# First raw-Bass version of a fused layer: layernorm, an S4 convolution and an int4-dequantised SwiGLU accumulated onto the residual

A Trainium2 kernel in raw Bass, reviewed for correctness before it was run.

## The reference

~~~python
import numpy as np
import jax
import jax.numpy as jnp
def _softmax(x, axis=-1):
    return jax.nn.softmax(x, axis=axis)
def _gelu(x):
    return jax.nn.gelu(x, approximate=True)
def _silu(x):
    return jax.nn.silu(x)
def _sigmoid(x):
    return jax.nn.sigmoid(x)
def _layernorm(x, axis=-1, eps=1e-05):
    m = jnp.mean(x, axis=axis, keepdims=True)
    v = jnp.var(x, axis=axis, keepdims=True)
    return (x - m) / jnp.sqrt(v + eps)
def _scatter_add(tgt, idx, src, axis=0):
    return tgt.at[idx].add(src)
def _segment_sum(src, seg, n):
    return jax.ops.segment_sum(src, seg, n)
kernel_name = 'mk_prb_d1_jaxref_r4_ea2a1b'
def setup_inputs(seed: int=0):
    np.random.seed(seed)
    _w = jnp.asarray
    def _L0_attn_setup():
        import jax, jax.numpy as jnp
        import numpy as np
        N_STATE = 64
        SEQ_L = 1024
        BATCH, HCH = (16, 128)
        DT_MIN, DT_MAX = (0.001, 0.1)
        def _make_DPLR_HiPPO(N):
            P = np.sqrt(1 + 2 * np.arange(N))
            A = P[:, None] * P[None, :]
            A = np.tril(A) - np.diag(np.arange(N))
            nhippo = -A
            p = 0.5 * np.sqrt(2 * np.arange(1, N + 1) + 1.0)
            q = 2 * p
            S = nhippo + p[:, None] * q[None, :]
            Lambda, V = np.linalg.eig(S)
            Vc = V.conj().T
            p_t = Vc @ p
            q_t = Vc @ q.conj()
            return (Lambda, p_t, q_t, Vc)
        def _ri(z):
            return np.stack([z.real, z.imag], axis=-1).astype(np.float32)
        def _cplx(x_ri):
            return x_ri[..., 0] + 1j * x_ri[..., 1]
        def _s4_kernel(Lambda, p, q, B, Ct, step, L):
            Omega = jnp.exp(-2j * jnp.pi * (jnp.arange(L) / L))
            g = 2.0 / step * ((1.0 - Omega) / (1.0 + Omega))
            c = 2.0 / (1.0 + Omega)
            denom = g[:, None] - Lambda[None, :]
            cauchy = lambda v: (v[None, :] / denom).sum(-1)
            k00 = cauchy(Ct.conj() * B)
            k01 = cauchy(Ct.conj() * p)
            k10 = cauchy(q.conj() * B)
            k11 = cauchy(q.conj() * p)
            at_roots = c * (k00 - k01 * (1.0 / (1.0 + k11)) * k10)
            return jnp.fft.ifft(at_roots, L).real
        key = jax.random.key(seed)
        k_u, k_ct, k_b, k_d, k_ls = jax.random.split(key, 5)
        Lambda, p, q, Vc = _make_DPLR_HiPPO(N_STATE)
        u = jax.random.normal(k_u, (BATCH, HCH, SEQ_L), dtype=jnp.float32)
        Ct_ri = jax.random.normal(k_ct, (1, N_STATE, 2), dtype=jnp.float32) / np.sqrt(N_STATE)
        Bp = jax.random.normal(k_b, (N_STATE, 1), dtype=jnp.float32) / np.sqrt(N_STATE)
        D = jax.random.uniform(k_d, (1,), dtype=jnp.float32)
        log_step = jax.random.uniform(k_ls, (1,), dtype=jnp.float32, minval=np.log(DT_MIN), maxval=np.log(DT_MAX))
        return {'u': u, 'Lambda_ri': jnp.asarray(_ri(Lambda)), 'p_ri': jnp.asarray(_ri(p)), 'q_ri': jnp.asarray(_ri(q)), 'Vc_ri': jnp.asarray(_ri(Vc)), 'Ct_ri': Ct_ri, 'Bp': Bp, 'D': D, 'log_step': log_step}
    _L0_attn_in = _L0_attn_setup()
    def _L0_ffn_setup():
        import jax, jax.numpy as jnp
        import numpy as np
        GROUP = 64
        def dequantize(W_q, scale, zero):
            out, half = W_q.shape
            hi = W_q >> 4 & 15
            lo = W_q & 15
            w = jnp.stack([hi, lo], axis=-1).reshape(out, half * 2).astype(scale.dtype)
            w = w.reshape(out, -1, GROUP)
            w = (w - zero[:, :, None]) * scale[:, :, None]
            return w.reshape(out, half * 2)
        key = jax.random.key(seed)
        ks = jax.random.split(key, 10)
        hidden, inter = (1024, 2752)
        B, S = (4, 256)
        x = jax.random.normal(ks[0], (B, S, hidden), dtype=jnp.float32)
        gate_Wq = jax.random.randint(ks[1], (inter, hidden // 2), 0, 64, dtype=jnp.int32)
        up_Wq = jax.random.randint(ks[2], (inter, hidden // 2), 0, 64, dtype=jnp.int32)
        down_Wq = jax.random.randint(ks[3], (hidden, inter // 2), 0, 64, dtype=jnp.int32)
        gate_scale = jax.random.uniform(ks[4], (inter, hidden // GROUP)) * 0.01 + 0.0001
        gate_zero = jax.random.uniform(ks[5], (inter, hidden // GROUP)) * 15.0
        up_scale = jax.random.uniform(ks[6], (inter, hidden // GROUP)) * 0.01 + 0.0001
        up_zero = jax.random.uniform(ks[7], (inter, hidden // GROUP)) * 15.0
        down_scale = jax.random.uniform(ks[8], (hidden, inter // GROUP)) * 0.01 + 0.0001
        down_zero = jax.random.uniform(ks[9], (hidden, inter // GROUP)) * 15.0
        return {'x': x, 'gate_Wq': gate_Wq, 'up_Wq': up_Wq, 'down_Wq': down_Wq, 'gate_scale': gate_scale, 'gate_zero': gate_zero, 'up_scale': up_scale, 'up_zero': up_zero, 'down_scale': down_scale, 'down_zero': down_zero}
    _L0_ffn_in = _L0_ffn_setup()
    _d = {'L0_attn_u': _L0_attn_in['u'], 'L0_attn_Lambda_ri': _L0_attn_in['Lambda_ri'], 'L0_attn_p_ri': _L0_attn_in['p_ri'], 'L0_attn_q_ri': _L0_attn_in['q_ri'], 'L0_attn_Vc_ri': _L0_attn_in['Vc_ri'], 'L0_attn_Ct_ri': _L0_attn_in['Ct_ri'], 'L0_attn_Bp': _L0_attn_in['Bp'], 'L0_attn_D': _L0_attn_in['D'], 'L0_attn_log_step': _L0_attn_in['log_step'], 'L0_ffn_gate_Wq': _L0_ffn_in['gate_Wq'], 'L0_ffn_up_Wq': _L0_ffn_in['up_Wq'], 'L0_ffn_down_Wq': _L0_ffn_in['down_Wq'], 'L0_ffn_gate_scale': _L0_ffn_in['gate_scale'], 'L0_ffn_gate_zero': _L0_ffn_in['gate_zero'], 'L0_ffn_up_scale': _L0_ffn_in['up_scale'], 'L0_ffn_up_zero': _L0_ffn_in['up_zero'], 'L0_ffn_down_scale': _L0_ffn_in['down_scale'], 'L0_ffn_down_zero': _L0_ffn_in['down_zero']}
    _x0 = _d['L0_attn_u']
    _d['L0_attn_u'] = jax.random.normal(jax.random.fold_in(jax.random.key(seed), 1), (1, 2048, 1024), dtype=_x0.dtype)
    del _x0
    return _d
def reference(L0_attn_u, L0_attn_Lambda_ri, L0_attn_p_ri, L0_attn_q_ri, L0_attn_Vc_ri, L0_attn_Ct_ri, L0_attn_Bp, L0_attn_D, L0_attn_log_step, L0_ffn_gate_Wq, L0_ffn_up_Wq, L0_ffn_down_Wq, L0_ffn_gate_scale, L0_ffn_gate_zero, L0_ffn_up_scale, L0_ffn_up_zero, L0_ffn_down_scale, L0_ffn_down_zero):
    def _L0_attn_ref(u, Lambda_ri, p_ri, q_ri, Vc_ri, Ct_ri, Bp, D, log_step):
        import jax, jax.numpy as jnp
        import numpy as np
        N_STATE = 64
        SEQ_L = 1024
        BATCH, HCH = (16, 128)
        DT_MIN, DT_MAX = (0.001, 0.1)
        def _make_DPLR_HiPPO(N):
            P = np.sqrt(1 + 2 * np.arange(N))
            A = P[:, None] * P[None, :]
            A = np.tril(A) - np.diag(np.arange(N))
            nhippo = -A
            p = 0.5 * np.sqrt(2 * np.arange(1, N + 1) + 1.0)
            q = 2 * p
            S = nhippo + p[:, None] * q[None, :]
            Lambda, V = np.linalg.eig(S)
            Vc = V.conj().T
            p_t = Vc @ p
            q_t = Vc @ q.conj()
            return (Lambda, p_t, q_t, Vc)
        def _ri(z):
            return np.stack([z.real, z.imag], axis=-1).astype(np.float32)
        def _cplx(x_ri):
            return x_ri[..., 0] + 1j * x_ri[..., 1]
        def _s4_kernel(Lambda, p, q, B, Ct, step, L):
            Omega = jnp.exp(-2j * jnp.pi * (jnp.arange(L) / L))
            g = 2.0 / step * ((1.0 - Omega) / (1.0 + Omega))
            c = 2.0 / (1.0 + Omega)
            denom = g[:, None] - Lambda[None, :]
            cauchy = lambda v: (v[None, :] / denom).sum(-1)
            k00 = cauchy(Ct.conj() * B)
            k01 = cauchy(Ct.conj() * p)
            k10 = cauchy(q.conj() * B)
            k11 = cauchy(q.conj() * p)
            at_roots = c * (k00 - k01 * (1.0 / (1.0 + k11)) * k10)
            return jnp.fft.ifft(at_roots, L).real
        L = u.shape[-1]
        Lambda = _cplx(Lambda_ri)
        p = _cplx(p_ri)
        q = _cplx(q_ri)
        Vc = _cplx(Vc_ri)
        Ct = _cplx(Ct_ri).reshape(-1)
        B = (Vc @ Bp.astype(Vc.dtype)).reshape(-1)
        step = jnp.exp(log_step)[0]
        K = _s4_kernel(Lambda, p, q, B, Ct, step, L).astype(u.dtype)
        n = 2 * L
        y = jnp.fft.irfft(jnp.fft.rfft(u, n=n) * jnp.fft.rfft(K, n=n), n=n)[..., :L]
        return y + D[0] * u
    def _L0_ffn_ref(x, gate_Wq, up_Wq, down_Wq, gate_scale, gate_zero, up_scale, up_zero, down_scale, down_zero):
        import jax, jax.numpy as jnp
        import numpy as np
        GROUP = 64
        def dequantize(W_q, scale, zero):
            out, half = W_q.shape
            hi = W_q >> 4 & 15
            lo = W_q & 15
            w = jnp.stack([hi, lo], axis=-1).reshape(out, half * 2).astype(scale.dtype)
            w = w.reshape(out, -1, GROUP)
            w = (w - zero[:, :, None]) * scale[:, :, None]
            return w.reshape(out, half * 2)
        Wg = dequantize(gate_Wq, gate_scale, gate_zero)
        Wu = dequantize(up_Wq, up_scale, up_zero)
        Wd = dequantize(down_Wq, down_scale, down_zero)
        g = jnp.einsum('bsh,ih->bsi', x, Wg)
        u = jnp.einsum('bsh,ih->bsi', x, Wu)
        h = jax.nn.silu(g) * u
        return jnp.einsum('bsi,hi->bsh', h, Wd)
    x = L0_attn_u
    xn = _layernorm(x, axis=-1)
    x = x + _L0_attn_ref(xn, L0_attn_Lambda_ri, L0_attn_p_ri, L0_attn_q_ri, L0_attn_Vc_ri, L0_attn_Ct_ri, L0_attn_Bp, L0_attn_D, L0_attn_log_step) + _L0_ffn_ref(xn, L0_ffn_gate_Wq, L0_ffn_up_Wq, L0_ffn_down_Wq, L0_ffn_gate_scale, L0_ffn_gate_zero, L0_ffn_up_scale, L0_ffn_up_zero, L0_ffn_down_scale, L0_ffn_down_zero)
    return x
_drawn_inputs = setup_inputs
def setup_inputs(seed=0):
    import zlib
    import numpy as np
    out = dict(_drawn_inputs(seed))
    spreads = {}
    factors = {'L0_attn_Lambda_ri': 8.0,
     'L0_attn_p_ri': 8.0,
     'L0_attn_q_ri': 8.0,
     'L0_attn_Vc_ri': 8.0,
     'L0_attn_Ct_ri': 8.0,
     'L0_attn_Bp': 8.0}
    for name, (base, spread) in spreads.items():
        noise = np.random.default_rng([zlib.crc32(name.encode()), seed]).standard_normal(out[name].shape)
        drawn = base * np.exp(spread * noise) if base else spread * noise
        out[name] = jnp.asarray(drawn.astype(out[name].dtype))
    for name, factor in factors.items():
        out[name] = (out[name] * factor).astype(out[name].dtype)
    return out
~~~

## The kernel

A first version; none has passed the check yet.

The kernel normalises x, transposes it on TensorE and keeps it as an fp16 high/low pair. It then streams int4 gate, up and down weights in ten groups of 256 hidden units plus a 192-unit tail, dequantising them on VectorE and splitting them on ScalarE and GpSimd. During the tail group it builds the S4 kernel with a Cauchy sum, a 128 x 8 inverse DFT and a Toeplitz strip laid out through DRAM. The convolution then reuses the transposed x and adds into the same resident accumulator. All synchronisation is by hand with monotonic semaphores, and groups 1 to 8 run in four loop trips of two groups.

~~~python
import numpy as np
import concourse.bass as bass
from concourse import mybir
from contextlib import ExitStack
S, H, I, NS = 2048, 1024, 2752, 64
P = 128
GROUP = 64
CH = 2 * P
NG = I // CH
TAIL = (I - NG * CH) // 2
SB = 512
NB = S // SB
KC = H // P
NT = S // P
SLAB = 512
L = H
M8 = L // P
XS, WS, KS = 2.0 ** 10, 2.0 ** 12, 2.0 ** 12
EPS = 1e-5
def s4_plus_int4_swiglu(nc, x_d, raw_gate, raw_up, raw_down, sz_gate, sz_up, sz_down,
                        tail_gate, tail_up, tail_down, tsz_gate, tsz_up, tsz_down,
                        lam_d, p_d, q_d, vc_d, ct_d, bp_d, d_d, ls_d,
                        ident_d, flip_d, angle_d, small_d, dft_d, twiddle_d, out_d):
    f32, f16, i32 = mybir.dt.float32, mybir.dt.float16, mybir.dt.int32
    ALU, ACT, AX = mybir.AluOpType, mybir.ActivationFunctionType, mybir.AxisListType
    ctx = ExitStack()
    with ctx:
        def sb(name, shape, dt=f32):
            return ctx.enter_context(nc.sbuf_tensor(name, shape, dt))
        def sem(name):
            return ctx.enter_context(nc.semaphore(name))
        acc = sb("acc", [P, NT, H])
        xh = sb("xh", [P, KC, S], f16)
        xl = sb("xl", [P, KC, S], f16)
        w_gu = [sb(f"w_gu{i}", [P, 2, 2, KC, CH], f16) for i in range(2)]
        w_dn = sb("w_dn", [P, 2, 2, H], f16)
        hh = sb("hh", [P, 2, 2, SB], f16)
        hl = sb("hl", [P, 2, 2, SB], f16)
        sil = sb("sil", [P, 2, SB])
        hf = sb("hf", [P, 2, SB])
        raw = sb("raw", [P, 2, SLAB], i32)
        sz = sb("sz", [P, 2, 2 * SLAB])
        wf = sb("wf", [P, 2, 2 * SLAB])
        ident = sb("ident", [P, P])
        stats = sb("stats", [P, 2, 2, 6])
        mv = sb("mv", [P, NT, 2])
        negm = sb("negm", [P, NT])
        vs = sb("vs", [P, NT])
        rstd = sb("rstd", [P, NT])
        half = sb("half", [P, 1])
        par = sb("par", [P, 5, 2])
        vcb = sb("vcb", [P, NS, 2])
        bpb = sb("bpb", [P, NS])
        vw = sb("vw", [P, 8])
        sc = sb("sc", [P, 8])
        d_sb = sb("d_sb", [1, 1])
        cs8 = sb("cs8", [P, 2, M8])
        e = sb("e", [P, 24, M8])
        kcol = sb("kcol", [P, M8])
        zrow = sb("zrow", [1, 2 * P])
        xn = w_gu[1][:, :, :, :, :].rearrange("p a b k c -> p (a b k c)").bitcast(f32)[:, 0:2 * H]\
            .rearrange("p (j h) -> p j h", j=2)
        s4w = w_gu[1][:, :, :, :, :].rearrange("p a b k c -> p (a b k c)").bitcast(f32)\
            .rearrange("p (j h) -> p j h", j=4)
        strip = w_gu[1][:, 0, :, :, :].rearrange("p b k c -> p b (k c)")\
            .rearrange("p b (n t) -> p b n t", n=2)
        angle = sz
        kshift = wf
        dft = raw[:, 0, 0:2 * P].bitcast(f32).rearrange("p (j a) -> p j a", j=2)
        flip = raw[:, 0, 2 * P:3 * P].bitcast(f32)
        twiddle = raw[:, 1, 0:P].bitcast(f32)
        krow = raw[0:M8, 1, P:2 * P].bitcast(f32)
        pg = [ctx.enter_context(nc.psum_tensor(f"pg{i}", [P, SB], f32)) for i in range(2)]
        pu = [ctx.enter_context(nc.psum_tensor(f"pu{i}", [P, SB], f32)) for i in range(2)]
        po = [ctx.enter_context(nc.psum_tensor(f"po{i}", [P, SB], f32)) for i in range(4)]
        kpad = nc.dram_tensor("kpad", [CH + L], f32, kind="Internal").ap()
        x_in = [sem(f"x_in{j}") for j in range(NT)]
        slab_in = [sem(f"slab_in{j}") for j in range(2)]
        ident_in, par_in, tab_in, kpad_out, kshift_in, out_done = \
            (sem(n) for n in ("ident_in", "par_in", "tab_in", "kpad_out", "kshift_in", "out_done"))
        consts, stat_done, rstd_done, xn_done, xt_done, xhi_done, xlo_done = \
            (sem(n) for n in ("consts", "stat_done", "rstd_done", "xn_done", "xt_done", "xhi_done", "xlo_done"))
        gate_done, up_done, down_done, silu_done, hf_done, hhi_done, hlo_done, acc_done = \
            (sem(n) for n in ("gate_done", "up_done", "down_done", "silu_done", "hf_done", "hhi_done",
                              "hlo_done", "acc_done"))
        wprep_done, whi_done, wlo_done, dve_order = \
            (sem(n) for n in ("wprep_done", "whi_done", "wlo_done", "dve_order"))
        dve_order_loop = sem("dve_order_loop")
        step_done, cauchy_done, s4_read, dft_done, krow_done, kzero_done, kt_done = \
            (sem(n) for n in ("step_done", "cauchy_done", "s4_read", "dft_done", "krow_done",
                              "kzero_done", "kt_done"))
        resolvent_done, roots_done, kcol_done, flip_done, shi_done, slo_done = \
            (sem(n) for n in ("resolvent_done", "roots_done", "kcol_done", "flip_done", "shi_done", "slo_done"))
        conv_done, conv_added, pool_order = (sem(n) for n in ("conv_done", "conv_added", "pool_order"))
        def rows(tail):
            return TAIL if tail else P
        def words(k, tail):
            return 2 * (2 * TAIL) if tail and k < 4 else SLAB
        def raw_view(slot, k, tail):
            n = rows(tail) if k >= 4 else P
            return raw[0:n, slot, 0:words(k, tail)]
        def sz_view(slot, k, tail):
            n = rows(tail) if k >= 4 else P
            w = words(k, tail)
            if k >= 4:
                v = sz[0:n, slot, 0:2 * w].rearrange("p (z w) -> p z w", z=2)
                return [v[:, z:z + 1, :].broadcast_to((n, 2, w)) for z in range(2)]
            v = sz[0:n, slot, 0:2 * w].rearrange("p (c z w) -> p c z w", c=2, z=2)
            return [v[:, None, :, z, :].broadcast_to((n, 2, 2, w // 2)) for z in range(2)]
        def wf_view(slot, k, tail, dt=f32):
            n = rows(tail) if k >= 4 else P
            w = words(k, tail)
            v = wf[0:n, slot, 0:2 * w]
            v = v.bitcast(dt) if dt != f32 else v
            if k >= 4:
                return v.rearrange("p (a w) -> p a w", a=2)
            return v.rearrange("p (a c w) -> p a c w", a=2, c=2)
        def w_flat(slot, k, tail):
            n = rows(tail) if k >= 4 else P
            w = words(k, tail)
            if k >= 4:
                return wf[0:n, slot, 0:2 * w].rearrange("p (a w) -> p a w", a=2)
            return wf[0:n, slot, 0:2 * w].rearrange("p (c w) -> p c w", c=4)
        def w_dest(parity, k, part, tail):
            if k >= 4:
                return w_dn[0:rows(tail), part, :, (k - 4) * SLAB:(k - 3) * SLAB]
            return w_gu[parity][:, k // 2, part, 4 * (k % 2):4 * (k % 2) + 4, 0:2 * rows(tail)]
        X_LATER = (range(4, 8), range(8, NT))
        LOOP = (1, NG - 1)
        block = ctx.enter_context(nc.Block())
        @block.sync
        def _(sp):
            def load_slab(g, k, tail=False, free=True):
                slot = k % 2
                if free:
                    sp.wait_ge(wprep_done, 6 * g + k - 1)
                n = rows(tail) if k >= 4 else P
                w = words(k, tail)
                q = (n + 31) // 32
                if tail:
                    r = (tail_gate, tail_up, tail_down)[k // 2]
                    z = (tsz_gate, tsz_up, tsz_down)[k // 2]
                    r = r[:, (k % 2) * w:(k % 2 + 1) * w]
                    z = z[:, (k % 2) * 2 * w:(k % 2 + 1) * 2 * w]
                else:
                    r = (raw_gate, raw_up, raw_down)[k // 2]
                    z = (sz_gate, sz_up, sz_down)[k // 2]
                    r = r[bass.ds(g, 1), :, (k % 2) * w:(k % 2 + 1) * w].rearrange("g p w -> (g p) w")
                    z = z[bass.ds(g, 1), :, (k % 2) * 2 * w:(k % 2 + 1) * 2 * w].rearrange("g q w -> (g q) w")
                sp.dma_start(raw[0:n, slot, 0:w], r).then_inc(slab_in[slot], 16)
                sp.dma_start(sz[0:n, slot, 0:2 * w], z[:, None, :].broadcast_to((q, 32, 2 * w)))\
                    .then_inc(slab_in[slot], 16)
            for k in range(6):
                load_slab(0, k, free=k >= 2)
            for k in range(6):
                load_slab(1, k)
            with sp.Fori(0, (LOOP[1] - LOOP[0]) // 2) as it:
                for half_turn in range(2):
                    for k in range(6):
                        load_slab(2 * it + (LOOP[0] + half_turn + 1), k)
            for k in range(6):
                load_slab(NG, k, tail=True)
            sp.wait_ge(wprep_done, 6 * NG + 6)
            for j in range(2):
                sp.dma_start(angle[:, j, :], angle_d[j:j + 1, :].broadcast_to((P, L))).then_inc(tab_in, 16)
            sp.dma_start(dft, dft_d).then_inc(tab_in, 16)
            sp.dma_start(flip, flip_d).then_inc(tab_in, 16)
            sp.dma_start(twiddle, twiddle_d).then_inc(tab_in, 16)
            sp.dma_start(cs8[:, :, :], small_d).then_inc(tab_in, 16)
            sp.wait_ge(kzero_done, 1)
            sp.dma_start(kpad[0:CH][None, :], zrow[0:1, :]).then_inc(kpad_out, 16)
            sp.wait_ge(krow_done, 1)
            sp.dma_start(kpad[CH:CH + L].rearrange("(b a) -> b a", b=M8), krow).then_inc(kpad_out, 16)
            sp.wait_ge(kpad_out, 32)
            for n in range(2):
                src = bass.AP(kpad.tensor, 2 - n, [[2, P], [1, L]])
                sp.dma_start(kshift[:, n, :], src).then_inc(kshift_in, 16)
            for st in range(NT):
                sp.wait_ge(conv_added, 2 * st + 2)
                sp.dma_start(out_d[st * P:(st + 1) * P, :], acc[:, st, :]).then_inc(out_done, 16)
            sp.wait_ge(out_done, 16 * NT)
        @block.gpsimd
        def _(pool):
            pool.memset(half[:, :], -0.5).then_inc(pool_order, 1)
            pool.memset(zrow[:, :], 0.0).then_inc(kzero_done, 1)
            pool.memset(sc[:, 7:8], float(np.e)).then_inc(pool_order, 1)
            pool.wait_ge(pool_order, 2)
            def normalize(j):
                pool.wait_ge(stat_done, j + 1)
                pool.tensor_tensor(rstd[:, j:j + 1], vs[:, j:j + 1], half[:, :], ALU.pow).then_inc(rstd_done, 1)
                pool.wait_ge(rstd_done, j + 1)
                if j >= 2:
                    pool.wait_ge(xt_done, 2 * j - 2)
                pool.tensor_scalar(xn[:, j % 2, :], acc[:, j, :], negm[:, j:j + 1], rstd[:, j:j + 1],
                                   ALU.add, ALU.mult).then_inc(xn_done, 1)
            def w_low(g, k, parity, tail=False):
                pool.wait_ge(whi_done, 6 * g + k + 1)
                pool.tensor_tensor(w_dest(parity, k, 1, tail), w_flat(k % 2, k, tail), w_dest(parity, k, 0, tail),
                                   ALU.subtract).then_inc(wlo_done, 1)
            def h_low(g, b, t, tail=False):
                n = rows(tail)
                pool.wait_ge(hhi_done, 8 * g + 2 * b + t + 1)
                pool.tensor_tensor(hl[0:n, b % 2, t, :], hf[0:n, t, :], hh[0:n, b % 2, t, :],
                                   ALU.subtract).then_inc(hlo_done, 1)
            def group(g, parity, first=False, tail=False, next_tail=False):
                for b in range(NB):
                    if first and b < 2:
                        for j in X_LATER[b]:
                            normalize(j)
                    h_low(g, b, 0, tail)
                    if not tail:
                        if b == 1:
                            w_low(g + 1, 0, 1 - parity, next_tail)
                        if b == 3:
                            w_low(g + 1, 3, 1 - parity, next_tail)
                    h_low(g, b, 1, tail)
                    if not tail and b == 2:
                        w_low(g + 1, 1, 1 - parity, next_tail)
                        w_low(g + 1, 2, 1 - parity, next_tail)
                    if b == 0:
                        w_low(g, 4, parity, tail)
                        w_low(g, 5, parity, tail)
            for k in range(2):
                w_low(0, k, 0)
            for j in range(4):
                normalize(j)
            for k in range(2, 4):
                w_low(0, k, 0)
            group(0, 0, first=True)
            pool.wait_ge(par_in, 16 * 13)
            pool.tensor_tensor(sc[:, 1:2], sc[:, 7:8], sc[:, 0:1], ALU.pow).then_inc(step_done, 1)
            with pool.Fori(0, (LOOP[1] - LOOP[0]) // 2) as it:
                for half_turn in range(2):
                    group(2 * it + (LOOP[0] + half_turn), (LOOP[0] + half_turn) % 2)
            group(NG - 1, (NG - 1) % 2, next_tail=True)
            group(NG, NG % 2, tail=True)
        @block.scalar
        def _(act):
            act.dma_start(ident[:, :], ident_d).then_inc(ident_in, 16)
            for j in range(NT):
                act.dma_start(acc[:, j, :], x_d[j * P:(j + 1) * P, :]).then_inc(x_in[j], 16)
            for h2 in range(2):
                for i, src in enumerate((lam_d, p_d, q_d, ct_d)):
                    act.dma_start(par[h2 * NS:(h2 + 1) * NS, i, :], src).then_inc(par_in, 16)
                act.dma_start(vcb[h2 * NS:(h2 + 1) * NS, :, :], vc_d).then_inc(par_in, 16)
            act.dma_start(bpb[:, :], bp_d.rearrange("n a -> a n").broadcast_to((P, NS))).then_inc(par_in, 16)
            act.dma_start(sc[:, 0:1], ls_d[:, None].broadcast_to((P, 1))).then_inc(par_in, 16)
            act.dma_start(d_sb[:, :], d_d[:, None]).then_inc(par_in, 16)
            def x_high(j):
                for hf2 in range(2):
                    act.wait_ge(xt_done, 2 * j + hf2 + 1)
                    act.activation(xh[:, 4 * hf2:4 * hf2 + 4, j * P:(j + 1) * P],
                                   po[2 * (j % 2) + hf2][:, :].rearrange("p (k s) -> p k s", k=4),
                                   ACT.Copy).then_inc(xhi_done, 1)
            def w_high(g, k, parity, tail=False, first=False):
                act.wait_ge(wprep_done, 6 * g + k + 1)
                if not first:
                    if k < 4:
                        act.wait_ge(up_done, 8 * g - 8)
                    else:
                        act.wait_ge(down_done, 32 * g)
                act.activation(w_dest(parity, k, 0, tail), w_flat(k % 2, k, tail), ACT.Copy)\
                    .then_inc(whi_done, 1)
            def silu(g, b, t, first, tail):
                n = rows(tail)
                idx = 8 * g + 2 * b + t
                act.wait_ge(gate_done, idx + 1)
                if not (first and b == 0):
                    act.wait_ge(hf_done, idx - 1)
                act.activation(sil[0:n, t, :], pg[t][0:n, :], ACT.Silu, scale=1.0 / (XS * WS))\
                    .then_inc(silu_done, 1)
            def h_high(g, b, t, first, tail):
                n = rows(tail)
                act.wait_ge(hf_done, 8 * g + 2 * b + t + 1)
                if not (first and b < 2):
                    act.wait_ge(down_done, 32 * g + 8 * b - 8)
                act.activation(hh[0:n, b % 2, t, :], hf[0:n, t, :], ACT.Copy).then_inc(hhi_done, 1)
            def group(g, parity, first=False, tail=False, next_tail=False):
                for b in range(NB):
                    if first and b < 2:
                        for j in X_LATER[b]:
                            x_high(j)
                    silu(g, b, 0, first, tail)
                    h_high(g, b, 0, first, tail)
                    if not tail:
                        if b == 1:
                            if first:
                                act.wait_ge(xt_done, 2 * NT)
                            w_high(g + 1, 0, 1 - parity, next_tail)
                        if b == 3:
                            w_high(g + 1, 3, 1 - parity, next_tail)
                    silu(g, b, 1, first, tail)
                    h_high(g, b, 1, first, tail)
                    if not tail and b == 2:
                        w_high(g + 1, 1, 1 - parity, next_tail)
                        w_high(g + 1, 2, 1 - parity, next_tail)
                    if b == 0:
                        w_high(g, 4, parity, tail, first)
                        w_high(g, 5, parity, tail, first)
            for k in range(2):
                w_high(0, k, 0, first=True)
            for j in range(4):
                x_high(j)
            for k in range(2, 4):
                w_high(0, k, 0, first=True)
            group(0, 0, first=True)
            with act.Fori(0, (LOOP[1] - LOOP[0]) // 2) as it:
                for half_turn in range(2):
                    group(2 * it + (LOOP[0] + half_turn), (LOOP[0] + half_turn) % 2)
            group(NG - 1, (NG - 1) % 2, next_tail=True)
            group(NG, NG % 2, tail=True)
            for n in range(2):
                for c in range(2):
                    act.wait_ge(flip_done, 2 * n + c + 1)
                    act.activation(strip[:, 0, n, c * SB:(c + 1) * SB], (pg, pu)[n][c][:, :], ACT.Copy,
                                   scale=KS).then_inc(shi_done, 1)
        @block.tensor
        def _(pe):
            pe.wait_ge(ident_in, 16)
            def x_transpose(j):
                pe.wait_ge(xn_done, j + 1)
                for hf2 in range(2):
                    if j >= 2:
                        pe.wait_ge(xlo_done, 2 * j + hf2 - 3)
                    for kk in range(4):
                        first_h = 2 * P * (2 * hf2 + kk % 2) + kk // 2
                        last = pe.transpose(po[2 * (j % 2) + hf2][:, kk * P:(kk + 1) * P],
                                            xn[:, j % 2, first_h:first_h + 2 * P - 1:2], ident[:, :])
                    last.then_inc(xt_done, 1)
            def project(g, b, t, mat, parity, first, tail):
                n = rows(tail)
                idx = 8 * g + 2 * b + t
                bank = (pg, pu)[mat][t]
                if not (first and b == 0):
                    pe.wait_ge((silu_done, hf_done)[mat], idx - 1)
                w = w_gu[parity]
                toks = slice(b * SB, (b + 1) * SB)
                for k in range(KC):
                    for wp, xp in ((0, xh), (0, xl), (1, xh)):
                        last = pe.matmul(bank[0:n, :], w[:, mat, wp, k, t * n:(t + 1) * n], xp[:, k, toks],
                                         start=(k == 0 and wp == 0 and xp is xh), stop=(k == KC - 1 and wp == 1))
                last.then_inc((gate_done, up_done)[mat], 1)
            def down(g, b, tail=False, first=False):
                n = rows(tail)
                pe.wait_ge(hlo_done, 8 * g + 2 * b + 2)
                for d in range(8):
                    st, hd = d // 2, d % 2
                    if not (first and b == 0 and d < 4):
                        pe.wait_ge(acc_done, 32 * g + 8 * b + d - 3)
                    for t in range(2):
                        for hp, wp in ((hh, 0), (hh, 1), (hl, 0)):
                            last = pe.matmul(po[d % 4][:, :], hp[0:n, b % 2, t, st * P:(st + 1) * P],
                                             w_dn[0:n, wp, t, hd * SB:(hd + 1) * SB],
                                             start=(t == 0 and wp == 0 and hp is hh),
                                             stop=(t == 1 and hp is hl))
                    last.then_inc(down_done, 1)
            def group(g, parity, first=False, tail=False, between=None):
                for b in range(NB):
                    if first:
                        pe.wait_ge(xlo_done, 8 * b + 8)
                    for t in range(2):
                        for mat in range(2):
                            if b == 0 and t == 0:
                                pe.wait_ge(wlo_done, 6 * g + 2 + 2 * mat)
                            if tail and b >= 2 and t == 0 and mat == 0:
                                pe.wait_ge(s4_read, b - 1)
                            project(g, b, t, mat, parity, first, tail)
                    if first and b < 2:
                        for j in X_LATER[b]:
                            x_transpose(j)
                    if between:
                        between(b)
                    if b == 0 and not first:
                        down(g - 1, NB - 1)
                    if b == 1:
                        pe.wait_ge(wlo_done, 6 * g + 6)
                        if first:
                            pe.wait_ge(xlo_done, 2 * NT)
                    if b >= 1:
                        down(g, b - 1, tail, first)
            def s4_steps(b):
                if b == 1:
                    pe.wait_ge(resolvent_done, 1)
                    pe.wait_ge(silu_done, 8 * NG + 3)
                    for m in range(M8):
                        last = pe.matmul(pg[0][:, 8 * m:8 * m + 8], s4w[:, 2, m:L:M8], vw[:, :],
                                         start=True, stop=True)
                    last.then_inc(cauchy_done, 1)
                if b == 2:
                    pe.wait_ge(roots_done, 1)
                    pe.wait_ge(silu_done, 8 * NG + 5)
                    pe.matmul(pg[0][:, 0:2 * M8], dft[:, 0, :], e[:, 1:3, :], start=True, stop=False)
                    pe.matmul(pg[0][:, 0:2 * M8], dft[:, 1, :], e[:, 0:2, :], start=False, stop=True)\
                        .then_inc(dft_done, 1)
                if b == 3:
                    pe.wait_ge(kcol_done, 1)
                    pe.wait_ge(silu_done, 8 * NG + 7)
                    pe.transpose(pg[0][0:M8, 0:P], kcol[:, :], ident[:, :]).then_inc(kt_done, 1)
            for j in range(4):
                x_transpose(j)
            group(0, 0, first=True)
            with pe.Fori(0, (LOOP[1] - LOOP[0]) // 2) as it:
                for half_turn in range(2):
                    group(2 * it + (LOOP[0] + half_turn), (LOOP[0] + half_turn) % 2)
            group(NG - 1, (NG - 1) % 2)
            group(NG, NG % 2, tail=True, between=s4_steps)
            pe.wait_ge(kshift_in, 32)
            pe.wait_ge(hf_done, 8 * NG + 8)
            pe.wait_ge(krow_done, 1)
            for n in range(2):
                for c in range(2):
                    pe.matmul((pg, pu)[n][c][:, :], flip, kshift[:, n, c * SB:(c + 1) * SB],
                              start=True, stop=True).then_inc(flip_done, 1)
            down(NG, NB - 1, True)
            pe.wait_ge(slo_done, 4)
            for st in range(NT):
                for c in range(2):
                    d = 2 * st + c
                    pe.wait_ge(acc_done, 32 * (NG + 1) - 3 + min(d, 3))
                    if d >= 4:
                        pe.wait_ge(conv_added, d - 3)
                    chunks = [k for k in range(KC) if 2 * P * (2 * (k // 4) + k % 2) < (c + 1) * SB]
                    for k in chunks:
                        h0, nib = 2 * P * (2 * (k // 4) + k % 2), (k // 2) % 2
                        t0 = max(c * SB, h0)
                        for xp, sp_ in ((xh, 0), (xh, 1), (xl, 0)):
                            last = pe.matmul(po[d % 4][:, t0 - c * SB:SB], xp[:, k, st * P:(st + 1) * P],
                                             strip[:, sp_, nib, t0 - h0:(c + 1) * SB - h0],
                                             start=(k == 0 and xp is xh and sp_ == 0),
                                             stop=(k == chunks[-1] and xp is xl))
                    last.then_inc(conv_done, 1)
        @block.vector
        def _(dve):
            chain = [0]
            def link(ins):
                chain[0] += 1
                ins.then_inc(dve_order, 1)
                dve.wait_ge(dve_order, chain[0])
            def x_stats(j):
                dve.wait_ge(x_in[j], 16)
                for c in range(2):
                    last = dve.bn_stats(stats[:, j % 2, c, :], acc[:, j, c * SB:(c + 1) * SB])
                link(last)
                link(dve.bn_aggr(mv[:, j, :], stats[:, j % 2, :, :].rearrange("p c s -> p (c s)")))
                link(dve.tensor_scalar(negm[:, j:j + 1], mv[:, j, 0:1], -1.0, None, ALU.mult))
                dve.tensor_scalar(vs[:, j:j + 1], mv[:, j, 1:2], XS ** -2, EPS * XS ** -2, ALU.mult, ALU.add)\
                    .then_inc(stat_done, 1)
            def x_low(j):
                for hf2 in range(2):
                    dst = (slice(None), slice(4 * hf2, 4 * hf2 + 4), slice(j * P, (j + 1) * P))
                    dve.wait_ge(xhi_done, 2 * j + hf2 + 1)
                    dve.tensor_tensor(xl[dst], po[2 * (j % 2) + hf2][:, :].rearrange("p (k s) -> p k s", k=4),
                                      xh[dst], ALU.subtract).then_inc(xlo_done, 1)
            def w_prep(g, k, tail=False, free=True):
                slot, n = k % 2, 6 * g + k
                dve.wait_ge(slab_in[slot], 32 * 3 * g + 32 * (k // 2 + 1))
                if free:
                    dve.wait_ge(wlo_done, n - 1)
                q = wf_view(slot, k, tail, i32)
                w = wf_view(slot, k, tail)
                r = raw_view(slot, k, tail)
                if k < 4:
                    r = r.rearrange("p (c w) -> p c w", c=2)
                scale, zero = sz_view(slot, k, tail)
                dve.tensor_scalar(q[:, 0], r, 4, 15, ALU.arith_shift_right, ALU.bitwise_and)
                dve.tensor_scalar(q[:, 1], r, 15, None, ALU.bitwise_and).then_inc(dve_order_loop, 1)
                dve.wait_ge(dve_order_loop, 2 * n + 1)
                dve.tensor_tensor(w, q, zero, ALU.subtract).then_inc(dve_order_loop, 1)
                dve.wait_ge(dve_order_loop, 2 * n + 2)
                for nib in range(2):
                    last = dve.scalar_tensor_tensor(out=w[:, nib], in0=w[:, nib], scalar=WS, in1=scale[:, nib],
                                                    op0=ALU.mult, op1=ALU.mult)
                last.then_inc(wprep_done, 1)
            def h_mult(g, b, t, first, tail):
                n = rows(tail)
                idx = 8 * g + 2 * b + t
                dve.wait_ge(up_done, idx + 1)
                dve.wait_ge(silu_done, idx + 1)
                if not (first and b == 0):
                    dve.wait_ge(hlo_done, idx - 1)
                dve.scalar_tensor_tensor(out=hf[0:n, t, :], in0=pu[t][0:n, :], scalar=1.0 / (XS * WS),
                                         in1=sil[0:n, t, :], op0=ALU.mult, op1=ALU.mult).then_inc(hf_done, 1)
            def accumulate(g, b):
                for d in range(8):
                    part = acc[:, 4 * b + d // 2, (d % 2) * SB:(d % 2 + 1) * SB]
                    dve.wait_ge(down_done, 32 * g + 8 * b + d + 1)
                    dve.scalar_tensor_tensor(out=part, in0=po[d % 4][:, :], scalar=1.0 / WS, in1=part,
                                             op0=ALU.mult, op1=ALU.add).then_inc(acc_done, 1)
            def resolvent():
                dve.wait_ge(par_in, 16 * 13)
                dve.wait_ge(step_done, 1)
                dve.wait_ge(tab_in, 16 * 6)
                t3 = e[:, 0:16, :].rearrange("p a m -> p (a m)").rearrange("p (r n) -> p r n", r=2)
                link(dve.tensor_tensor(t3, vcb[:, :, :].rearrange("p n r -> p r n"),
                                       bpb[:, None, :].broadcast_to((P, 2, NS)), ALU.mult))
                link(dve.tensor_reduce(par[:, 4, :], t3, AX.X, ALU.add))
                ar = e[:, 16, 0:2]
                ai = e[:, 16, 2:4]
                br = e[:, 16, 4:6]
                bi = e[:, 16, 6:8]
                for dst, src in ((ar, (3, 2)), (br, (4, 1))):
                    for j in range(2):
                        dve.tensor_copy(dst[:, j:j + 1], par[:, src[j], 0:1])
                for dst, src in ((ai, (3, 2)), (bi, (4, 1))):
                    for j in range(2):
                        last = dve.tensor_copy(dst[:, j:j + 1], par[:, src[j], 1:2])
                link(last)
                def outer(a, b_):
                    return a[:, :, None].broadcast_to((P, 2, 2)), b_[:, None, :].broadcast_to((P, 2, 2))
                m = [e[:, 17 + j // 2, 4 * (j % 2):4 * (j % 2) + 4].rearrange("p (a b) -> p a b", a=2)
                     for j in range(4)]
                for o, (a, b_) in zip(m, ((ar, br), (ai, bi), (ar, bi), (ai, br))):
                    i0, i1 = outer(a, b_)
                    last = dve.tensor_tensor(o, i0, i1, ALU.mult)
                link(last)
                v = [e[:, 19, 4 * j:4 * j + 4].rearrange("p (a b) -> p a b", a=2) for j in range(2)]
                dve.tensor_tensor(v[0], m[0], m[1], ALU.add)
                link(dve.tensor_tensor(v[1], m[2], m[3], ALU.subtract))
                dve.tensor_copy(vw[0:NS, :], e[0:NS, 19, :])
                dve.tensor_scalar(vw[NS:P, 0:4], e[NS:P, 19, 4:8], -1.0, None, ALU.mult)
                dve.tensor_copy(vw[NS:P, 4:8], e[NS:P, 19, 0:4])
                link(dve.reciprocal(sc[:, 2:3], sc[:, 1:2]))
                link(dve.tensor_scalar(sc[:, 2:3], sc[:, 2:3], 2.0, None, ALU.mult))
                dve.tensor_scalar(sc[:, 3:5], par[:, 0, :], -1.0, None, ALU.mult)
                dve.tensor_scalar(sc[0:NS, 5:6], par[0:NS, 0, 0:1], -1.0, None, ALU.mult)
                dve.tensor_copy(sc[NS:P, 5:6], par[NS:P, 0, 1:2])
                dve.memset(sc[0:NS, 6:7], 0.0)
                link(dve.tensor_scalar(sc[NS:P, 6:7], sc[NS:P, 2:3], -1.0, None, ALU.mult))
                dve.wait_ge(up_done, 8 * NG)
                re, im, res = s4w[:, 0, :], s4w[:, 1, :], s4w[:, 2, :]
                dve.tensor_scalar(re, angle[:, 0, :], sc[:, 3:4], None, ALU.mult)
                dve.tensor_scalar(im, angle[:, 1, :], sc[:, 2:3], None, ALU.mult)
                link(dve.tensor_scalar(res, angle[:, 0, :], sc[:, 5:6], None, ALU.mult))
                dve.scalar_tensor_tensor(out=im, in0=angle[:, 0, :], scalar=sc[:, 4:5], in1=im,
                                         op0=ALU.mult, op1=ALU.add)
                link(dve.scalar_tensor_tensor(out=res, in0=angle[:, 1, :], scalar=sc[:, 6:7], in1=res,
                                              op0=ALU.mult, op1=ALU.add))
                dve.tensor_tensor(re, re, re, ALU.mult)
                link(dve.tensor_tensor(im, im, im, ALU.mult))
                link(dve.tensor_tensor(re, re, im, ALU.add))
                link(dve.reciprocal(re, re))
                dve.tensor_tensor(res, res, re, ALU.mult).then_inc(resolvent_done, 1)
            def cauchy_sums():
                dve.wait_ge(cauchy_done, 1)
                sums = pg[0][:, 0:8 * M8].rearrange("p (m j) -> p j m", j=8)
                dve.tensor_copy(e[:, 3:11, :], sums).then_inc(s4_read, 1)
            def roots():
                dve.wait_ge(s4_read, 1)
                r00, r01, r10, r11, i00, i01, i10, i11 = (e[:, 3 + j, :] for j in range(8))
                co, si = cs8[:, 0, :], cs8[:, 1, :]
                t = [e[:, 11 + j, :] for j in range(13)]
                mul, add, sub = ALU.mult, ALU.add, ALU.subtract
                dve.tensor_tensor(t[0], r01, r10, mul)
                dve.tensor_tensor(t[1], i01, i10, mul)
                dve.tensor_tensor(t[2], r01, i10, mul)
                dve.tensor_tensor(t[3], i01, r10, mul)
                dve.tensor_tensor(t[4], co, r11, mul)
                link(dve.tensor_tensor(t[5], co, i11, mul))
                dve.tensor_tensor(t[0], t[0], t[1], sub)
                dve.tensor_tensor(t[2], t[2], t[3], add)
                link(dve.tensor_scalar(t[4], t[4], 1.0, None, add))
                dve.tensor_tensor(t[6], t[4], t[4], mul)
                link(dve.tensor_tensor(t[7], t[5], t[5], mul))
                link(dve.tensor_tensor(t[6], t[6], t[7], add))
                link(dve.reciprocal(t[6], t[6]))
                link(dve.tensor_tensor(t[6], t[6], co, mul))
                dve.tensor_tensor(t[8], t[0], t[4], mul)
                dve.tensor_tensor(t[9], t[2], t[5], mul)
                dve.tensor_tensor(t[10], t[2], t[4], mul)
                link(dve.tensor_tensor(t[11], t[0], t[5], mul))
                dve.tensor_tensor(t[8], t[8], t[9], add)
                link(dve.tensor_tensor(t[10], t[10], t[11], sub))
                dve.tensor_tensor(t[8], t[8], t[6], mul)
                link(dve.tensor_tensor(t[10], t[10], t[6], mul))
                dve.tensor_tensor(t[8], r00, t[8], sub)
                link(dve.tensor_tensor(t[10], i00, t[10], sub))
                dve.tensor_tensor(t[0], co, t[8], mul)
                dve.tensor_tensor(t[1], si, t[10], mul)
                dve.tensor_tensor(t[2], co, t[10], mul)
                link(dve.tensor_tensor(t[3], si, t[8], mul))
                dve.tensor_tensor(e[:, 1, :], t[0], t[1], sub)
                link(dve.tensor_tensor(e[:, 2, :], t[2], t[3], add))
                dve.tensor_scalar(e[:, 0, :], e[:, 2, :], -1.0, None, mul).then_inc(roots_done, 1)
            def kernel_columns():
                dve.wait_ge(dft_done, 1)
                y = e[:, 3:5, :].rearrange("p r m -> p (r m)")
                dve.tensor_copy(y, pg[0][:, 0:2 * M8]).then_inc(s4_read, 1)
                dve.wait_ge(s4_read, 2)
                prod = e[:, 5:21, :].rearrange("p a m -> p (a m)").rearrange("p (b i) -> p b i", b=M8)
                link(dve.tensor_tensor(prod, twiddle.rearrange("p (b i) -> p b i", b=M8),
                                       y[:, None, :].broadcast_to((P, M8, 2 * M8)), ALU.mult))
                link(dve.tensor_reduce(kcol[:, :], prod, AX.X, ALU.add))
                dve.tensor_tensor(kcol[0:1, 0:1], kcol[0:1, 0:1], d_sb[:, :], ALU.add).then_inc(kcol_done, 1)
            def group(g, first=False, tail=False, next_tail=False):
                for b in range(NB):
                    if first and b < 2:
                        for j in X_LATER[b]:
                            x_stats(j)
                            if j >= X_LATER[b][0] + 2:
                                x_low(j - 2)
                        for j in X_LATER[b][-2:]:
                            x_low(j)
                    if tail and b == 2:
                        roots()
                    h_mult(g, b, 0, first, tail)
                    if not tail:
                        if b == 1:
                            w_prep(g + 1, 1, next_tail)
                        if b == 3:
                            w_prep(g + 1, 4, next_tail)
                    h_mult(g, b, 1, first, tail)
                    if tail and b == 1:
                        cauchy_sums()
                    if tail and b == 2:
                        kernel_columns()
                    if tail and b == 3:
                        dve.wait_ge(kt_done, 1)
                        dve.tensor_copy(krow, pg[0][0:M8, 0:P]).then_inc(krow_done, 1)
                    if b == 0 and not first:
                        accumulate(g - 1, NB - 1)
                    if b >= 1:
                        accumulate(g, b - 1)
                    if tail and b == 0:
                        resolvent()
                    if not tail:
                        w_prep(g + 1, (0, 2, 3, 5)[b], next_tail)
            w_prep(0, 0, free=False)
            w_prep(0, 1, free=False)
            for j in range(4):
                x_stats(j)
            for j in range(2):
                x_low(j)
            w_prep(0, 2)
            for j in range(2, 4):
                x_low(j)
            w_prep(0, 3)
            w_prep(0, 4)
            w_prep(0, 5)
            group(0, first=True)
            with dve.Fori(0, (LOOP[1] - LOOP[0]) // 2) as it:
                for half_turn in range(2):
                    group(2 * it + (LOOP[0] + half_turn))
            group(NG - 1, next_tail=True)
            group(NG, tail=True)
            for n in range(2):
                for c in range(2):
                    dve.wait_ge(shi_done, 2 * n + c + 1)
                    dve.scalar_tensor_tensor(out=strip[:, 1, n, c * SB:(c + 1) * SB], in0=(pg, pu)[n][c][:, :],
                                             scalar=KS, in1=strip[:, 0, n, c * SB:(c + 1) * SB],
                                             op0=ALU.mult, op1=ALU.subtract).then_inc(slo_done, 1)
            accumulate(NG, NB - 1)
            for d in range(2 * NT):
                part = acc[:, d // 2, (d % 2) * SB:(d % 2 + 1) * SB]
                dve.wait_ge(conv_done, d + 1)
                dve.scalar_tensor_tensor(out=part, in0=po[d % 4][:, :], scalar=1.0 / (XS * KS), in1=part,
                                         op0=ALU.mult, op1=ALU.add).then_inc(conv_added, 1)
def _constants():
    l = np.arange(L)
    ang = np.pi * l / L
    angle = np.stack([np.cos(ang), np.sin(ang)])
    small = np.stack([np.cos(ang).reshape(P, M8), np.sin(ang).reshape(P, M8)], axis=1)
    a = np.arange(P)
    th = 2 * np.pi * np.outer(a, a) / P
    dft = np.stack([np.cos(th), np.sin(th)], axis=1)
    t = a[:, None, None] + P * np.arange(M8)[None, :, None]
    tw = 2 * np.pi * t * np.arange(M8)[None, None, :] / L
    twiddle = np.concatenate([np.cos(tw), -np.sin(tw)], axis=2) / L
    f = np.float32
    return {"ident": np.eye(P, dtype=f), "flip": np.eye(P, dtype=f)[::-1].copy(), "angle": angle.astype(f),
            "small": small.astype(f), "dft": dft.astype(f), "twiddle": twiddle.reshape(P, -1).astype(f)}
def _proj_words(wq):
    t = wq.T.reshape(4, P, I)
    main = t[:, :, :NG * CH].reshape(4, P, NG, P, 2).transpose(2, 1, 0, 4, 3).reshape(NG, P, 4 * CH)
    tail = t[:, :, NG * CH:].reshape(4, P, TAIL, 2).transpose(1, 0, 3, 2).reshape(P, 8 * TAIL)
    return main, tail
def _proj_sz(scale, zero):
    t = np.stack([scale.T, zero.T]).reshape(2, 4, 4, I)
    main = t[..., :NG * CH].reshape(2, 4, 4, NG, P, 2).transpose(3, 2, 1, 0, 5, 4).reshape(NG, 4, 8 * CH)
    tail = t[..., NG * CH:].reshape(2, 4, 4, TAIL, 2).transpose(2, 1, 0, 4, 3).reshape(4, 16 * TAIL)
    return main, tail
def _down_words(wq):
    t = wq.T
    return t[:NG * P].reshape(NG, P, H), t[NG * P:]
def _down_sz(scale, zero):
    t = np.stack([scale.T, zero.T]).reshape(2, I // GROUP, 2, H // 2)
    t = t.transpose(1, 2, 0, 3).reshape(I // GROUP, 2 * H)
    return t[:4 * NG].reshape(NG, 4, 2 * H), t[4 * NG:]
def kernel(**inputs):
    import concourse.bacc as _bacc
    from concourse.bass_utils import run_bass_kernel_spmd as _run
    a = {k.replace("L0_attn_", "").replace("L0_ffn_", ""): np.asarray(v) for k, v in inputs.items()}
    rg, tg = _proj_words(a["gate_Wq"])
    ru, tu = _proj_words(a["up_Wq"])
    rd, td = _down_words(a["down_Wq"])
    zg, tzg = _proj_sz(a["gate_scale"], a["gate_zero"])
    zu, tzu = _proj_sz(a["up_scale"], a["up_zero"])
    zd, tzd = _down_sz(a["down_scale"], a["down_zero"])
    arrays = {"x": a["u"].reshape(S, H), "raw_gate": rg, "raw_up": ru, "raw_down": rd,
              "sz_gate": zg, "sz_up": zu, "sz_down": zd,
              "tail_gate": tg, "tail_up": tu, "tail_down": td,
              "tsz_gate": tzg, "tsz_up": tzu, "tsz_down": tzd,
              "lam": a["Lambda_ri"], "p": a["p_ri"], "q": a["q_ri"], "vc": a["Vc_ri"],
              "ct": a["Ct_ri"].reshape(NS, 2), "bp": a["Bp"], "d": a["D"], "ls": a["log_step"]}
    arrays.update(_constants())
    nc = _bacc.Bacc("TRN2", target_bir_lowering=False, num_devices=1)
    feeds, args = {}, []
    for name, arr in arrays.items():
        arr = np.ascontiguousarray(arr)
        feeds[f"in_{name}"] = arr
        args.append(nc.dram_tensor(f"in_{name}", arr.shape, mybir.dt.from_np(arr.dtype), kind="ExternalInput").ap())
    out = nc.dram_tensor("out", (S, H), mybir.dt.float32, kind="ExternalOutput").ap()
    s4_plus_int4_swiglu(nc, *args, out)
    r = _run(nc, [feeds], core_ids=[0])
    return r.results[0]["out"].reshape(1, S, H)
~~~

## The check

The check is the build for the chip, then a run in the instruction-level simulator with its race detector on. The run must end, and the outputs must be finite and agree with the reference within bounds. The ways it can end:

A. it passes
B. a data race: two accesses to the same memory (SBUF, PSUM or DRAM) that nothing orders, a PSUM bank conflict among them
C. a semaphore race: a wait that different increments can meet, or an increment or clear that is not ordered with a wait and can change what the wait sees
D. deadlock or hang: instructions wait on each other for ever, whether the build finds the cycle, the simulator stops, or the run times out
E. NaN or inf turns up in an output or on the way
F. wrong values: finite, but they differ from the reference by more than the check allows
G. a read of memory that was never written or still holds another tile's data, or an access out of bounds
H. the build refuses the kernel: no space, an operand or instruction that the hardware rules do not allow, or a check of the builder such as low-precision accumulation
I. the chip stops the program with an error

## The review, before the run

**Loop counts.** `LOOP = (1, 9)` gives four trips of two groups, so compute covers g = 1..8. SP loads g = 2..9 in its loop, after groups 0 and 1. The `group` calls for 9 and 10 (tail) are outside on every compute engine; on SP only the loads of group 10 come after the loop. The w_prep, w_high and w_low orders all come out as 0..5 per group, so `6 * g + k + 1` names the right slab.

**Slab ring.** `sp.wait_ge(wprep_done, 6 * g + k - 1)` frees raw and sz from slab n-2. `dve.wait_ge(wlo_done, n - 1)` frees wf. Each slot's `slab_in` rises by 96 per group. No later load on a slot is issued before the earlier wait has passed, so no foreign increment can meet it.

**Weights and h.**
- w_gu: `up_done >= 8 * g - 8` covers group g-2 of the group being written.
- w_dn: `down_done >= 32 * g`.
- hh: `32 * g + 8 * b - 8` is down(g, b-2).
- hf and sil use idx-1, which is two uses back. All are correct.

**Aliases.**
- xn sits in w_gu[1]. ScalarE waits `xt_done, 2 * NT` before writing group 1 there.
- The resolvent enters w_gu[1] after `up_done, 8 * NG`, and the tail group uses parity 0.
- The strip covers bytes 0..8191 and `res` starts at 8192.
- Tables enter raw and sz after all 66 preps.
- kshift enters wf after `krow_done`, which follows PE's wait `wlo_done, 6 * g + 6`.

**PSUM.** All eight banks are used. pg[0] is shared by the tail projection, Cauchy, DFT and transpose steps. PE waits `silu_done` 83, 85 and 87, then `s4_read, b - 1`, then `krow_done`. po passes from transposes to down through `xlo_done, 2 * NT`. Convolution enters it at `acc_done` 349..352. The strip's ScalarE and VectorE reads are serialised by `shi_done`.

**Deadlock.**
- Startup: the first four transposes need only x_low(0) and x_low(1), which precede w_prep(0,2).
- In group 0, b = 1, PE can finish its projections from b = 0 results, so the waiting x_high(8..15) is fed.
- At the end, down(10,3) needs accumulate(10,3), which follows the strip. The strip needs only flips that PE issued earlier.

**VectorE chains.** `link` or a semaphore wait separates every dependent pair in roots, resolvent and kernel_columns. A `link` on the last of several instructions covers the earlier ones by in-order completion. The Trainium skill's PSUM page calls this queue strict FIFO.

**Layout.** Chunk k holds h = 256(2(k//4) + k%2) + 2p + (k//2)%2 in x, the weights and the convolution. After the flip, strip[q, n, i] = kpad[256 - n - 2q + i] = K[i - n - 2q]. The source index runs from 1 to 1279, inside 1280 and all written. The first convolution matmul, k = 0, covers all 512 columns, so later partial-width matmuls accumulate on set bits.

**Maths.** With θ = πl/L, at_roots = e^{iθ}(s00 - cosθ·s01·s10 / (1 + cosθ·s11)). This matches `roots()` and never divides by 1 + Ω. The stacked `vw` gives real and imaginary sums. DFT signs and twiddle agree, and D is added to K[0].

**Numerics.** High/low fp16 drops only the low-low product. The strip overflows if |K| reaches 16. K[0] is roughly step times ΣCt·B, likely single digits or less. The 8x parameters cause some cancellation in the Schur term, within fp32's reach.

**Least trust: what the builder accepts.** Buffers sum to 212,592 bytes per partition, about 212,672 padded. The SBUF page's 208 KiB is 212,992, so only about 320 bytes remain for hidden constants. Two operand pairs differ in rank:
- `sz[0:n, slot, 0:2 * w]` against a (q, 32, 2w) source.
- `pg[0][:, 0:2 * M8]` against `e[:, 1:3, :]`.

Element counts agree in both. GpSimd `ALU.pow` and register-valued waits must also be accepted.

A 0.57, B 0.08, C 0.03, D 0.04, E 0.04, F 0.09, G 0.02, H 0.12, I 0.01

Forecast: A

## The result

The version passed the check.

## Why

One run is shown: the build accepted the kernel, and the simulator run ended with the race detector on and outputs within bounds. No earlier attempt or reduced variant is shown, so the reasons below come from reading. The slips are not run.

**Slab ring.** SP, VectorE, ScalarE and GpSimd all number slabs n = 6g + k. A raw or sz slot comes back every second slab. `sp.wait_ge(wprep_done, 6 * g + k - 1)` means slabs 0 to n-2 are prepared, so the slot's previous user has finished. `dve.wait_ge(wlo_done, n - 1)` does the same for wf. A wait one lower would let a load overwrite words still being read. Both DMAs of a slab add to `slab_in[slot]`, 96 per group. The next load on that slot cannot start until the previous wait has passed, so each threshold has one meaning.

**Loop trips.** NG is 10, so `LOOP = (1, NG - 1)` gives four trips covering groups 1 to 8. `link` counts in Python, and it is called only outside the `Fori` bodies. Inside them, w_prep waits on `dve_order_loop` at 2n + 1 and 2n + 2, which move with g. A `link` inside the loop would have kept one fixed threshold for all four trips, already met after the first.

**Reused SBUF.** Four of the hand-overs are traced here.
- xn sits in w_gu[1], and `act.wait_ge(xt_done, 2 * NT)` holds group 1's weights until all transposes have read it.
- The resolvent enters after `dve.wait_ge(up_done, 8 * NG)`, when group 9, the last with parity 1, is done. The tail has parity 0.
- The strip fills bytes 0 to 8191 of w_gu[1], and `res` starts at 8192.
- kshift overwrites wf only after `krow_done`. That signal follows PE's `wlo_done, 6 * g + 6`, which is 66 for the tail, so every slab has left wf.

**PSUM.** pg[0] serves both the tail projections and the S4 steps. PE waits for `silu_done` 83, 85 and 87 before each S4 write, and `pe.wait_ge(s4_read, b - 1)` before the next projection. The latter orders the projection after VectorE's read of the Cauchy sums. Convolution takes po at `acc_done` 349 to 352, then at `conv_added, d - 3`.

**Convolution sum.** The first chunk, k = 0, has h0 = 0 and covers all 512 columns. Only its first matmul carries start. A start on every chunk would clear the bank's bits, and earlier partial sums would be overwritten.

**Layout.** After the flip, partition q reads kpad[256 - n - 2q + i], which is K[i - n - 2q]. The transposes put h = h0 + 2q + n on partition q, so the product uses K[t - h]. The index runs from 1 to 1279, and the two kpad DMAs fill all 1280 entries.

**S4 formula.** With θ = πl/L, multiplying numerator and denominator by cosθ removes the 1/(1 + Ω) factor. The kernel therefore avoids the near-zero 1 + Ω at l = 512.

**Not settled.** The pass does not show how close the values came to the bounds. Nor does it show the size of K: `scale=KS` with KS = 4096 leaves the fp16 range near |K| = 16. A finite, correct output indicates that these inputs stayed below it, not that every step size would. The buffers total 212,592 bytes per partition. The build shows that they fit, but not how much room was left.

## On a chip

No chip run is shown. The Trainium skill's VectorE page reports that an unwaited read after a write on that engine can return stale data; the code waits on `dve_order`, `dve_order_loop` or `s4_read` between close dependent pairs, which should cover this. The accuracy of the Silu table and of GpSimd's `ALU.pow` on silicon is left open, since nothing shown measures either one.

## The review in hindsight

The forecast was right. What decided it was numbering every hand-over by the same slab, block or output counter and finding that each wait names the previous user of its slot. Following the aliases of w_gu[1], raw, sz and wf through chains of semaphores closed the places where one missing wait would have been a race.

The place named as least trustworthy was the builder. The byte count was correct, and the build accepted the tight fit, the operand pairs of unequal rank, the GpSimd power and the register-valued waits. No line shown could have settled those beforehand, so keeping 0.12 on H was reasonable.

Two steps were thin. "K[0] is roughly step times ΣCt·B, likely single digits or less" was a guess. The 8x factors on `Vc_ri`, `Bp` and `Ct_ri` multiply that product by 512, and the step can reach 0.1, so the margin below 16 deserved an estimate. The output path was not listed either. `sp.wait_ge(conv_added, 2 * st + 2)` orders each store after both halves of its row tile, and `out_done` closes the run.

## What to carry to other kernels

In a hand-synchronised kernel, give every slot one running number and check that each wait names the slot's previous user, including for buffers that alias others later on. Inside a device loop whose semaphores are not reset, a wait for something done in that trip needs a threshold that grows with the trip; a counter kept in Python alone stays fixed across the trips. When several matmuls of different widths accumulate into the same PSUM columns, check that start is set on the first of them alone, and which columns that first one writes. Work out the range of any value scaled into fp16 from the input factors.
